# A change to a kernel

A Trainium2 kernel in Tile for eight cores. Each change is traced through the code before it is run; then its result is given, and at the end why.

## The inputs

From the reference program:

~~~python
kernel_name = 'mk_seq_postln_d1_jaxref_r8_fe7d10'
~~~

The reference program's inputs, by name, type and shape, before any split over the cores:

~~~text
L0_attn_x: bfloat16 [2, 1024, 128]
L0_attn_W_in: bfloat16 [128, 512]
L0_attn_conv_w: bfloat16 [256, 1, 4]
L0_attn_conv_b: bfloat16 [256]
L0_attn_W_x: bfloat16 [256, 32]
L0_attn_W_dt: bfloat16 [256, 256]
L0_attn_b_dt: bfloat16 [256]
L0_attn_A_log: bfloat16 [16]
L0_attn_D: bfloat16 [256]
L0_attn_W_out: bfloat16 [256, 128]
L0_ffn_w_g: bfloat16 [128, 8]
L0_ffn_c_fc: bfloat16 [8, 128, 512]
L0_ffn_c_proj: bfloat16 [8, 512, 128]
~~~

## The kernel

This version passes the check below.

~~~python
import contextlib
import concourse.bass as bass
import concourse.tile as tile
from concourse import mybir
A = mybir.AluOpType
F = mybir.ActivationFunctionType
ET = mybir.EngineType
AX = mybir.AxisListType
bf = mybir.dt.bfloat16
f32 = mybir.dt.float32
u32 = mybir.dt.uint32
G8 = [list(range(8))]
NQ = 2
T = 1024 // NQ
H = T // 2
CAP = 640.0
LN_EPS = 1e-5
POOL_B = {0: (1, 4, 5), 1: (1, 3, 5)}
CARRY = (2, 3, 4)
def input_shard_spec():
    return {
        "L0_attn_x": ("core_a", None, None),
        "L0_attn_W_dt": (None, ("core_b", "hbm")),
        "L0_attn_b_dt": (("core_b", "hbm"),),
    }
def kernel(tc, ins, outs):
    nc = tc.nc
    v, s, pl, pe, sp = nc.vector, nc.scalar, nc.gpsimd, nc.tensor, nc.sync
    x, W_in, conv_w, conv_b = (ins["L0_attn_" + k] for k in ("x", "W_in", "conv_w", "conv_b"))
    W_x, W_dt, b_dt, A_log = (ins["L0_attn_" + k] for k in ("W_x", "W_dt", "b_dt", "A_log"))
    Dp, W_out = ins["L0_attn_D"], ins["L0_attn_W_out"]
    w_g, c_fc, c_proj = ins["L0_ffn_w_g"], ins["L0_ffn_c_fc"], ins["L0_ffn_c_proj"]
    out = outs[0]
    with (
        tc.sbuf_pool(name="c", bufs=1) as c,
        tc.sbuf_pool(name="w", bufs=2) as w,
        tc.psum_pool(name="ps", bufs=1) as ps_,
    ):
        def P(tag, shape, dt_=f32, name=None):
            return ps_.tile(shape, dt_, tag=tag, name=name or tag, bufs={"r": 3, "m": 1, "y": 1, "e": 2, "f": 1}[tag])
        wu = c.tile([128, 256], bf, name="wu")
        v.memset(wu[:], 0.0)
        xt = [c.tile([128, 4, 128], bf, name=f"xt{q}") for q in range(NQ)]
        cwb = c.tile([128, 2, 128, 4], bf, name="cwb")
        Wi = c.tile([128, 256], bf, name="Wi")
        sp.dma_start(out=xt[0][:], in_=x[0, 0:T, :].rearrange("(p j) d -> p j d", j=4))
        cwf = conv_w[:].rearrange("c o k -> o (c k)")
        for m in range(2):
            s.dma_start(out=cwb[:, m].rearrange("p c k -> p (c k)"), in_=cwf[:, 512 * m:512 * m + 512].to_broadcast([128, 512]))
        sp.dma_start(out=Wi[:], in_=W_in[:, 0:256])
        sp.dma_start(out=xt[1][:], in_=x[0, T:2 * T, :].rearrange("(p j) d -> p j d", j=4))
        s.preload_act_table_set("silu_and_others")
        cb = c.tile([128, 2], bf, name="cb")
        s.dma_start(out=cb[:], in_=conv_b[:].rearrange("(m p) -> p m", p=128))
        Wd = c.tile([128, 2, 64], bf, name="Wd")
        sp.dma_start(out=Wd[:], in_=W_dt[:].rearrange("(m p) n -> p m n", p=128))
        Wx = c.tile([128, 2, 32], bf, name="Wx")
        sp.dma_start(out=Wx[:], in_=W_x[:].rearrange("(m p) n -> p m n", p=128))
        bd = c.tile([128, 1], bf, name="bd")
        for h in range(2):
            sp.dma_start(out=bd[64 * h:64 * h + 64, :], in_=b_dt[:].unsqueeze(1))
        Al = c.tile([16, 1], bf, name="Al")
        sp.dma_start(out=Al[:], in_=A_log[:].unsqueeze(1))
        Dt = c.tile([128, 2], bf, name="Dt")
        sp.dma_start(out=Dt[:], in_=Dp[:].rearrange("(m p) -> p m", p=128))
        Wf = c.tile([128, 8, 512], bf, name="Wf")
        sp.dma_start(out=Wf[:], in_=c_fc[:].rearrange("e p h -> p e h"))
        Wo = c.tile([128, 4, 128], bf, name="Wo")
        wg = c.tile([128, 8], bf, name="wg")
        Wp = c.tile([128, 8, 4, 128], bf, name="Wp")
        xow = [c.tile([128, 128], bf, name=f"xow{q}") for q in range(NQ)]
        def late_loads():
            sp.dma_start(out=Wp[:], in_=c_proj[:].rearrange("e (p k) d -> p e k d", k=4))
            for h in range(2):
                sp.dma_start(out=Wo[64 * h:64 * h + 64], in_=W_out[:].rearrange("(g p) d -> p g d", p=64))
        pid_v = v.partition_id()
        pid_p = pl.partition_id()
        g_v = v.snap(pid_v % 4)
        b4_v = v.snap((pid_v // 4) * 4)
        g_p = pl.snap(pid_p % 4)
        ones = c.tile([128, 512], bf, name="ones")
        pl.memset(ones[:], 1.0)
        E = c.tile([128, 384], bf, name="E")
        pl.affine_select(E[:], ones[:, 0:384], [[-1, 384]], A.is_equal, 0.0, base=128, channel_multiplier=1)
        ident = E[:, 128:256]
        rep = c.tile([128, 2, 8, 8, 16], bf, name="rep")
        R16 = c.tile([16, 8, 16], bf, name="R16")
        bs = c.tile([128, 8, 64], bf, name="bs")
        bs0 = c.tile([128, 8, 64], bf, name="bs0")
        T3 = c.tile([128, 4, 128], bf, name="T3")
        M8 = c.tile([128, 8, 128], bf, name="M8")
        FB = c.tile([128, 128], bf, name="FB")
        io8 = c.tile([128, 8], u32, name="io8")
        nhalf = c.tile([128, 1], f32, name="nhalf")
        hf = c.tile([128, 1], f32, name="hf")
        ygz = [c.tile([128, 8, 64], bf, name=f"yg{q}") for q in range(NQ)]
        Wk = c.tile([128, 4, 256], bf, name="Wk")
        WBC = c.tile([128, 2, 2, 8, 16], bf, name="WBC")
        sel = c.tile([128, 2, 64], bf, name="sel")
        selD = c.tile([128, 2, 64], bf, name="selD")
        wz = c.tile([128, 64], bf, name="wz")
        Ap = c.tile([128, 1], f32, name="Ap")
        bdf = c.tile([128, 1], f32, name="bdf")
        nbd = c.tile([128, 1], f32, name="nbd")
        c30 = c.tile([128, 1], f32, name="c30")
        eps = c.tile([128, 1], f32, name="eps")
        Apos = c.tile([128, 1], f32, name="Apos")
        xT = c.tile([128, 3 + 1024], bf, name="xT")
        xc = [c.tile([128, 2, T], bf, name=f"xc{q}") for q in range(NQ)]
        zs = c.tile([128, NQ, H], bf, name="zs")
        cbd = c.tile([128, 2, 128], bf, name="cbd")
        Br = [c.tile([128, T], bf, name=f"Br{q}") for q in range(NQ)]
        Cr = [c.tile([128, T], bf, name=f"Cr{q}") for q in range(NQ)]
        dt = [c.tile([128, H], bf, name=f"dt{q}") for q in range(NQ)]
        du = [c.tile([128, H], bf, name=f"du{q}") for q in range(NQ)]
        us = [c.tile([128, 8, 2, H], bf, name=f"us{q}") for q in range(NQ)]
        def warm(n, tag="e", N=256):
            d = P(tag, [128, 512], name="warm")
            for _ in range(n):
                pe.matmul(d[:, 0:N], wu[:, 0:128], wu[:, 0:N], start=True, stop=True)
        def conv_weights(m):
            v.tensor_tensor(Wk[:, :, 128 * m:128 * m + 128].rearrange("p k c -> p c k"), cwb[:, m],
                            Wi[:, 128 * m:128 * m + 128].unsqueeze(2).to_broadcast([128, 128, 4]), A.mult)
        def transpose_x(q):
            tp = P("fy"[q], [128, T], bf, name="tp")
            for j in range(4):
                pe.transpose(tp[:, 128 * j:128 * j + 128], xt[q][:, j, :], ident)
            dst = xT[:, 3 + q * T:3 + (q + 1) * T].rearrange("d (p j) -> d j p", j=4)
            src = tp[:].rearrange("d (j p) -> d j p", j=4)
            if q == 0:
                s.activation(dst, src, F.Copy)
            else:
                v.tensor_copy(dst, src)
        def conv(q):
            for m in range(2):
                ps = P("r", [128, T], name="xcp")
                for k in range(4):
                    pe.matmul(ps[:], Wk[:, k, 128 * m:128 * m + 128], xT[:, q * T + k:q * T + k + T], start=k == 0, stop=False)
                pe.matmul(ps[:], cbd[:, m, :], ones[:], start=False, stop=True)
                s.activation(xc[q][:, m, :], ps[:], F.Silu)
        def conv0():
            for m in range(2):
                for c0, c1 in ((0, H), (H, T)):
                    ps = P("r", [128, T], name="xcp")
                    for k in range(4):
                        pe.matmul(ps[:, c0:c1], Wk[:, k, 128 * m:128 * m + 128], xT[:, k + c0:k + c1], start=k == 0, stop=k == 3)
                    s.activation(xc[0][:, m, c0:c1], ps[:, c0:c1], F.Silu, bias=cb[:, m:m + 1])
        def zgate():
            ps = P("f", [128, NQ, H], name="zp")
            for q in range(NQ):
                for h in range(2):
                    pe.matmul(ps[64 * h:64 * h + 64, q, :], wz[:], xT[:, 3 + q * T + h * H:3 + q * T + (h + 1) * H], start=True, stop=True)
            s.activation(zs[:].rearrange("p q t -> p (q t)"), ps[:].rearrange("p q t -> p (q t)"), F.Silu)
        dtp, up, ex, eL = {}, {}, {}, {}
        def delta_mm(q):
            dtp[q] = P("e", [128, H], name="dtp")
            up[q] = P("e", [128, H], name="up")
            for m in range(2):
                for h in range(2):
                    pe.matmul(dtp[q][64 * h:64 * h + 64, :], Wd[:, m, :], xc[q][:, m, h * H:(h + 1) * H], start=m == 0, stop=m == 1)
            xm = w.tile([128, H], f32, tag="xm", name="xm")
            ex[q] = w.tile([128, H], f32, tag="ex", name="ex")
            if q == 0:
                v.tensor_scalar(xm[:], dtp[q][:], bdf[:], 30.0, A.add, A.min)
                s.activation(ex[q][:], xm[:], F.Exp)
            else:
                s.activation(xm[:], dtp[q][:], F.Relu, bias=nbd[:], scale=-1.0)
                s.activation(ex[q][:], xm[:], F.Exp, bias=c30[:], scale=-1.0)
        def up_mm(q):
            for m in range(2):
                for h in range(2):
                    pe.matmul(up[q][64 * h:64 * h + 64, :], sel[:, m, :], xc[q][:, m, h * H:(h + 1) * H], start=m == 0, stop=m == 1)
        def delta_ln(q):
            eL[q] = w.tile([128, H], f32, tag="L", name="L")
            s.activation(eL[q][:], ex[q][:], F.Ln, bias=1.0)
        def delta_dt(q):
            v.scalar_tensor_tensor(dt[q][:], dtp[q][:], bdf[:], eL[q][:], A.add, A.max)
        def delta_du(q):
            v.tensor_tensor(du[q][:], up[q][:], dt[q][:], A.mult)
        def u_dma(q, js):
            for j in js:
                for h in range(2):
                    k = 64 * h + 8 * j
                    sp.dma_start(out=us[q][:, j, h, :], in_=du[q][k:k + 8, :].unsqueeze(1).to_broadcast([8, 16, H]))
        def bc(q, a):
            dst = (Br, Cr)[a][q]
            ps = P("fm"[a], [128, T], name="bcp")
            for m in range(2):
                pe.matmul(ps[:], WBC[:, m, a].rearrange("p c n -> p (c n)"), xc[q][:, m, :], start=m == 0, stop=m == 1)
            s.activation(dst[:], ps[:], F.Copy)
        at, bt, ht, hct = {}, {}, {}, {}
        yps = {}
        def rep_mm(src, j):
            ps = P("r", [128, T], name="rp")
            for h in range(2):
                pe.matmul(ps[:, h * H:(h + 1) * H], rep[:, h, j].rearrange("k c n -> k (c n)"), src[:], start=True, stop=True)
            return ps
        def rep_a(q, j):
            act_a(q, j, rep_mm(dt[q], j))
        def act_a(q, j, ps):
            at[q, j] = w.tile([128, T], f32, tag="a", name="a", bufs=12)
            s.activation(at[q, j][:], ps[:], F.Exp, scale=Ap[:])
        def rep_u(q, j):
            ps = rep_mm(du[q], j)
            s.activation(us[q][:, j].rearrange("p h t -> p (h t)"), ps[:], F.Copy)
        def emit_b(q, j, src=None):
            t = w.tile([128, T], bf, tag="b", name="b", bufs=8)
            if src is None:
                src = us[q][:, j].rearrange("p h t -> p (h t)")
            (pl if j in POOL_B[q] else v).tensor_tensor(t[:], src, Br[q][:], A.mult)
            bt[q, j] = t
        def emit_scan(q, j):
            t = w.tile([128, T], bf, tag="h", name="hh", bufs=10)
            init = 0.0 if q == 0 or j in CARRY else ht[q - 1, j][:, T - 1:T]
            v.tensor_tensor_scan(t[:], at[q, j][:], bt[q, j][:], init, A.mult, A.add)
            ht[q, j] = t
        def carry(j):
            s.activation(bt[1, j][:, 0:1], ht[0, j][:, T - 1:T], F.Identity, scale=at[1, j][:, 0:1], bias=bt[1, j][:, 0:1])
        def emit_hc(q, j, eng=None):
            t = w.tile([128, T], bf, tag="hc", name="hc", bufs=8)
            (eng or pl).tensor_tensor(t[:], ht[q, j][:], Cr[q][:], A.mult)
            hct[q, j] = t
        def emit_y(q, j):
            if j == 0:
                yps[q] = P("y", [128, H], name="y")
                for m in range(2):
                    for h in range(2):
                        pe.matmul(yps[q][64 * h:64 * h + 64, :], selD[:, m, :], xc[q][:, m, h * H:(h + 1) * H], start=m == 0, stop=False)
            for h in range(2):
                pe.matmul(yps[q][64 * h:64 * h + 64, :], bs[:, j, :], hct[q, j][:, h * H:(h + 1) * H], start=False, stop=j == 7)
        ya = [c.tile([128, 8, 64], bf, name=f"ya{q}") for q in range(NQ)]
        ca = [c.tile([128, 8, 16], bf, name=f"ca{q}") for q in range(NQ)]
        oa = [c.tile([128, 8, 128], bf, name=f"oa{q}") for q in range(NQ)]
        X = {}
        def gate_y(q):
            v.tensor_tensor(ygz[q][:, bass.ds(b4_v, 4), :], yps[q][:].rearrange("p (t s) -> p s t", s=4),
                            zs[:, q, :].rearrange("p (t s) -> p s t", s=4), A.mult)
        def exchange_y(q):
            n = X["cc"].remote_dma_broadcast_einops(ya[q][:], ygz[q][:], remote_sem=X["cc"].sems[q], rearrange="R p S f -> S p R f")
            X["cc"].wait_inc(X["cc"].sems[q], n, acquire=[ya[q][:]])
        def ln_stats(src):
            st = w.tile([128, 6], f32, tag="st", name="st")
            v.bn_stats(st[:], src)
            mv = w.tile([128, 2], f32, tag="mv", name="mv")
            v.bn_aggr(mv[:], st[:])
            rs = w.tile([128, 1], f32, tag="rs", name="rs")
            ve = w.tile([128, 1], f32, tag="ve", name="ve")
            v.tensor_scalar(ve[:], mv[:, 1:2], LN_EPS, None, A.add)
            pl.tensor_tensor(rs[:], ve[:], nhalf[:], A.pow)
            return mv, rs
        def ln_stats_act(q, src):
            st = w.tile([128, 6], f32, tag="st", name="st")
            v.bn_stats(st[:], src)
            if q == 0:
                emit_b(1, 6)
            mv = w.tile([128, 2], f32, tag="mv", name="mv")
            v.bn_aggr(mv[:], st[:])
            rs = w.tile([128, 1], f32, tag="rs", name="rs")
            if q == 0:
                lv = w.tile([128, 1], f32, tag="lv", name="lv")
                s.activation(lv[:], mv[:, 1:2], F.Ln, bias=eps[:])
                s.activation(nmean[:], mv[:, 0:1], F.Copy, scale=-1.0)
                s.activation(rs[:], lv[:], F.Exp, scale=-0.5)
            else:
                s.activation(rs[:], mv[:, 1:2], F.Abs_reciprocal_sqrt, bias=eps[:])
            return mv, rs
        xb = [c.tile([128, 128], bf, name=f"xb{q}") for q in range(NQ)]
        oh = [c.tile([128, 2, 8], bf, name=f"oh{q}") for q in range(NQ)]
        ohp = c.tile([128, NQ, 2, 8], f32, name="ohp")
        pw = [c.tile([128, 2], f32, name=f"pw{q}") for q in range(NQ)]
        xT1 = [c.tile([128, 128], bf, name=f"xT1_{q}") for q in range(NQ)]
        tk, nms, cen = {}, {}, {}
        nmean = c.tile([128, 1], f32, name="nmean")
        def tokens_r(q):
            tk[q] = P("m", [128, 128], name="po")
            pe.matmul(tk[q][:], ident, xow[q][:], start=True, stop=False)
        def tokens_a(q):
            po = tk[q]
            for r in range(8):
                for h in range(2):
                    hs = slice(64 * h, 64 * h + 64)
                    pe.matmul(po[hs, :], ya[q][hs, r, :], Wo[hs, r % 4, :], start=False, stop=r == 7)
            if q == 0:
                rp7 = rep_mm(dt[1], 7)
                emit_scan(1, 2)
            tk[q] = (po,) + ln_stats_act(q, po[:])
            if q == 1:
                cen[q] = w.tile([128, 128], bf, tag="cen", name="cen")
                v.tensor_scalar(cen[q][:], po[:], tk[q][1][:, 0:1], None, A.subtract)
            if q == 0:
                nms["rp7"] = rp7
        def tokens_b(q):
            sx, mv, rs = tk[q]
            if q == NQ - 1:
                dg = w.tile([128, 128], bf, tag="dg", name="dg")
                v.tensor_scalar(dg[:], ident, rs[:], None, A.mult)
                tp = P("y", [128, 128], name="tp1")
                pe.matmul(tp[:], cen[q][:], dg[:], start=True, stop=True)
                pl.tensor_scalar(xb[q][:], cen[q][:], rs[:], None, A.mult)
                tk[q] = tp
                return
            else:
                nm = w.tile([128, 1], f32, tag="nm", name="nm")
                s.activation(nm[:], nmean[:], F.Copy, scale=rs[:])
                s.activation(xb[q][:], sx[:], F.Identity, bias=nm[:], scale=rs[:])
                act_a(1, 7, nms["rp7"])
            tp = P("f", [128, 128], bf, name="tp1")
            pe.transpose(tp[:], xb[q][:], ident)
            tk[q] = tp
        def tokens_c(q):
            if q == NQ - 1:
                v.tensor_copy(xT1[q][:], tk[q][:])
            else:
                s.activation(xT1[q][:], tk[q][:], F.Copy)
        gt = {}
        def gate_l(q):
            lp = gt[q] = P("m", [128, 8], name="lp")
            pe.matmul(lp[:], xT1[q][:], wg[:], start=True, stop=True)
        def gate_max(q):
            tv = gt[q, "v"] = w.tile([128, 8], f32, tag="tv", name="tv")
            v.max(tv[:], gt[q][:])
        def gate_ix(q):
            tv = gt[q, "v"]
            ti = gt[q, "i"] = w.tile([128, 8], u32, tag="ti", name="ti")
            v.max_index(ti[:], tv[:], gt[q][:])
            d = w.tile([128, 1], f32, tag="d", name="d")
            v.tensor_tensor(d[:], tv[:, 0:1], tv[:, 1:2], A.subtract)
            tk[q] = d
        def gate_oh(q):
            v.tensor_tensor(oh[q][:], io8[:].unsqueeze(1).to_broadcast([128, 2, 8]),
                            gt[q, "i"][:, 0:2].unsqueeze(2).to_broadcast([128, 2, 8]), A.is_equal)
        def gate_t(q):
            t = w.tile([128, 1], f32, tag="t", name="t")
            s.activation(t[:], tk[q][:], F.Tanh, scale=0.5)
            tk[q] = t
        def gate_b(q):
            if q == 0:
                for k in range(2):
                    s.activation(pw[q][:, k:k + 1], tk[q][:], F.Identity, bias=hf[:], scale=0.5 - k)
                for k in range(2):
                    s.activation(ohp[:, q, k, :], oh[q][:, k, :], F.Copy, scale=pw[q][:, k:k + 1])
                return
            for k in range(2):
                v.tensor_scalar(pw[q][:, k:k + 1], tk[q][:], 0.5 - k, 0.5, A.mult, A.add)
            v.tensor_tensor(ohp[:, q], oh[q][:], pw[q][:].unsqueeze(2).to_broadcast([128, 2, 8]), A.mult)
        def ffn(q, tags, sizes, after):
            ggs = {}
            eo = {}
            def fc(e):
                split = q == 1 and e in (0, 7)
                pss = []
                for k in range(4):
                    if k == 0 or (k == 2 and (q, e) == (1, 0)):
                        pss.append(P("m" if (q, e) == (1, 2) else "r", [128, 4, 128], name="fp"))
                    pe.matmul(pss[-1][:, k, :], Wf[:, e].rearrange("d (p k) -> d k p", k=4)[:, k, :], xT1[q][:], start=True, stop=True)
                if split:
                    ggs[e] = []
                    for i in range(2):
                        gh = w.tile([128, 2, 128], bf, tag="gh", name="gh", bufs=4)
                        s.activation(gh[:], pss[i % len(pss)][:, 2 * i:2 * i + 2, :], F.Gelu)
                        ggs[e] += [gh[:, 0, :], gh[:, 1, :]]
                else:
                    gg = w.tile([128, 4, 128], bf, tag="gg", name="gg", bufs=5)
                    s.activation(gg[:], pss[0][:], F.Gelu)
                    ggs[e] = [gg[:, k, :] for k in range(4)]
            first = [sum(sizes[:i]) for i in range(len(sizes))]
            def proj(e):
                i = max(i for i in range(len(sizes)) if first[i] <= e)
                if e == first[i]:
                    eo[i] = P(tags[i], [128, sizes[i], 128], name="eo")
                for k in range(4):
                    pe.matmul(eo[i][:, e - first[i], :], ggs[e][k], Wp[:, e, k, :], start=k == 0, stop=k == 3)
            after(-1, eo)
            ahead = 3 + q
            for e in range(ahead):
                fc(e)
                if e == 1 - q:
                    after(-0.7, eo)
            after(-0.5, eo)
            for e in range(8):
                if e + ahead < 8:
                    fc(e + ahead)
                after(e - 0.25, eo)
                proj(e)
                after(e, eo)
            return eo
        def exchange_oh(q):
            n = X["cc"].remote_dma_broadcast_einops(ca[q][:], oh[q][:].rearrange("p k e -> p (k e)"),
                                                    remote_sem=X["cc"].sems[2 + q], repeat="R p f -> S p R f")
            X["cc"].wait_inc(X["cc"].sems[2 + q], n, acquire=[ca[q][:]])
        cnt = {}
        csum = c.tile([128, 2, 16], bf, name="csum")
        def count(q2):
            if q2 == 0:
                cnt["b"] = P("f", [128, NQ, 2, 8], name="base")
            base = cnt["b"]
            first = q2 == 0
            def add(o, m, src, stop=False):
                nonlocal first
                pe.matmul(o, m, src, start=first, stop=stop)
                first = False
            def flat(q):
                return base[:, q].rearrange("p k e -> p (k e)")
            all_ = ones[:, 0:128]
            for r in range(8):
                add(flat(q2), M8[:, r, :], ca[q2][:, r, :])
            if q2 == 1:
                add(flat(0), FB[:], csum[:, 0, :])
                for g in range(2):
                    add(base[:, :, 1, :], all_, csum[:, g, 0:8].unsqueeze(1).to_broadcast([128, NQ, 8]), stop=g == 1)
            else:
                for r in range(8):
                    add(flat(1), all_ if r < 4 else FB[:], ca[q2][:, r, :])
                for r in range(8):
                    add(base[:, :, 1, :], all_, ca[q2][:, r, 0:8].unsqueeze(1).to_broadcast([128, NQ, 8]))
            return base
        def weights():
            base = count(1)
            kw = w.tile([128, 2, 8], f32, tag="kw", name="kw")
            v.scalar_tensor_tensor(kw[:], base[:, 1], CAP, ohp[:, 1], A.is_lt, A.mult)
            k0 = w.tile([128, 2, 8], f32, tag="k0", name="k0")
            v.scalar_tensor_tensor(k0[:], base[:, 0], CAP, oh[0][:], A.is_lt, A.mult)
            wq = w.tile([128, 8], f32, tag="wq", name="wq")
            v.tensor_tensor(wq[:], kw[:, 0, :], kw[:, 1, :], A.add)
            keep = w.tile([128, 2], f32, tag="keep", name="keep")
            v.tensor_reduce(keep[:], k0[:], AX.X, A.add)
            return wq, keep
        S0 = {}
        so0 = c.tile([128, 128], f32, name="so0")
        def choices0(k, e0):
            if e0 == 0:
                S0["mk", k] = c.tile([128, 8, 128], bf, name=f"mk{k}")
            v.tensor_tensor(S0["mk", k][:, e0:e0 + 2, :], S0["eo"][e0 // 2][:],
                            ohp[:, 0, k, e0:e0 + 2].unsqueeze(2).to_broadcast([128, 2, 128]), A.mult)
        def choices_mm(k, e0, n):
            if (k, e0) == (0, 0):
                S0["s"] = P("e", [128, 2, 128], name="S0")
            S0[k] = S0["s"][:, k, :]
            for e in range(e0, e0 + n):
                pe.matmul(S0[k], ident, S0["mk", k][:, e, :], start=k + e == 0, stop=k == 1 and e == 7)
        def finish(q, so_, mv, rs):
            ob = c.tile([128, 128], bf, name=f"ob{q}")
            v.tensor_scalar(ob[:], so_[:], mv[:, 0:1], rs[:], A.subtract, A.mult)
            dst = out[:, q * T:(q + 1) * T, :].rearrange("b (p g) d -> p b (g d)", g=4)
            parts = [slice(0, 64), slice(64, 128)] if q else [slice(0, 128)]
            got = []
            for i, p in enumerate(parts):
                sem = X["cc"].sems[4 + q + i]
                got.append((sem, X["cc"].remote_dma_broadcast_einops(oa[q][p], ob[p], remote_sem=sem, repeat="R p f -> S p R f")))
            for i, p in enumerate(parts):
                X["cc"].wait_inc(*got[i], acquire=[oa[q][p]])
                (pl if q and not i else sp).dma_start(out=dst[p], in_=oa[q][p].rearrange("p (b g) d -> p b (g d)", b=2))
        with tc.manual_schedule(engines={ET.Activation, ET.PE, ET.DVE, ET.Pool, ET.SP}):
            v.memset(xT[:, 0:3], 0.0)
            v.memset(c30[:], 30.0)
            v.memset(eps[:], LN_EPS)
            warm(9)
            transpose_x(0)
            warm(3)
            for m in range(2):
                conv_weights(m)
            v.tensor_copy(R16[:], ident[0:16, 0:16].unsqueeze(1).to_broadcast([16, 8, 16]))
            for m in range(2):
                v.tensor_copy(sel[:, m, :], E[:, bass.ds(g_v * 64 + (128 - 128 * m), 64)])
            for m in range(2):
                v.tensor_copy(WBC[:, m], Wx[:, m, :].rearrange("p (a n) -> p a n", a=2).unsqueeze(2).to_broadcast([128, 2, 8, 16]))
            for m in range(2):
                v.tensor_scalar(cbd[:, m, :], ident, cb[:, m:m + 1], None, A.mult)
            v.tensor_copy(bdf[:], bd[:])
            v.tensor_scalar(nbd[:], bd[:], -1.0, 30.0, A.mult, A.add)
            conv0()
            transpose_x(1)
            for h in range(2):
                r = slice(64 * h, 64 * h + 64)
                pl.tensor_copy(rep[r, h].rearrange("k j c n -> k (j c) n"),
                               ident[r, 64 * h:64 * h + 64].unsqueeze(2).to_broadcast([64, 64, 16]))
                pl.memset(rep[r, 1 - h], 0.0)
            pl.affine_select(bs0[:], ones[:].rearrange("p (j k) -> p j k", j=8), [[128, 8], [-16, 64]], A.is_ge, 0.0,
                             base=0, channel_multiplier=1)
            pl.affine_select(bs[:], bs0[:], [[-128, 8], [16, 64]], A.is_ge, 0.0, base=15, channel_multiplier=-1)
            pl.iota(io8[:], [[1, 8]], base=0, channel_multiplier=0)
            pl.memset(T3[:, 0, :], 0.0)
            for k, op in ((1, A.is_gt), (2, A.is_ge)):
                pl.affine_select(T3[:, k, :], ones[:, 0:128], [[1, 128]], op, 0.0, base=0, channel_multiplier=-1)
            pl.memset(T3[:, 3, :], 1.0)
            pl.memset(nhalf[:], -0.5)
            pl.memset(hf[:], 0.5)
            for q in range(NQ):
                pl.memset(ygz[q][:], 0.0)
            for q in range(NQ):
                pl.tensor_copy(xow[q][:], xt[q][:, bass.ds(g_p, 1), :].rearrange("p o d -> p (o d)"))
            def masks():
                for r in range(8):
                    k = pl.snap((pid_p + (7 - r)) // 8 + pid_p // 4)
                    pl.tensor_copy(M8[:, r, :], T3[:, bass.ds(k + (r < 4), 1), :].rearrange("p o t -> p (o t)"))
                pl.tensor_copy(FB[:], T3[:, bass.ds((pid_p // 4) * 3, 1), :].rearrange("p o t -> p (o t)"))
            s.preload_act_table_set("natural_log_exp_and_others")
            delta_mm(0)
            Aps = P("m", [128, 512], name="Aps")
            pe.matmul(Aps[:, 0:1], R16[:].rearrange("k c n -> k (c n)"), Al[:], start=True, stop=True)
            s.activation(Apos[:], Aps[:, 0:1], F.Exp)
            delta_ln(0)
            bc(0, 0)
            up_mm(0)
            warm(9, "y")
            for m in range(2):
                v.tensor_scalar(selD[:, m, :], sel[:, m, :], Dt[:, m:m + 1], None, A.mult)
            delta_dt(0)
            v.tensor_scalar(Ap[:], Apos[:], -1.0, None, A.mult)
            delta_du(0)
            u_dma(0, range(2, 8))
            late_loads()
            rep_a(0, 0)
            b00 = w.tile([128, T], bf, tag="b", name="b", bufs=8)
            for h, tag in ((0, "r"), (1, "y")):
                ps = P(tag, [128, H], name="rp")
                pe.matmul(ps[:], rep[:, h, 0].rearrange("k c n -> k (c n)"), du[0][:], start=True, stop=True)
                v.tensor_tensor(b00[:, h * H:(h + 1) * H], ps[:], Br[0][:, h * H:(h + 1) * H], A.mult)
            bt[0, 0] = b00
            rep_u(0, 1)
            rep_a(0, 1)
            bc(0, 1)
            xs = contextlib.ExitStack()
            X["cc"] = xs.enter_context(tc.collective(replica_groups=G8, sems=7, shared_outs=[t[:] for t in ya + ca + oa]))
            pl.dma_start(out=wz[:], in_=W_in[:, bass.ds(g_p * 64 + 256, 64)])
            masks()
            emit_b(0, 1)
            pl.dma_start(out=wg[:], in_=w_g[:, :])
            emit_scan(0, 0)
            emit_hc(0, 0)
            for j in range(2, 7):
                rep_a(0, j)
            s.preload_act_table_set("silu_and_others")
            conv(1)
            zgate()
            s.preload_act_table_set("natural_log_exp_and_others")
            emit_scan(0, 1)
            emit_b(0, 2)
            emit_b(0, 3)
            emit_hc(0, 1)
            emit_b(0, 4)
            emit_b(0, 5)
            emit_scan(0, 2)
            emit_hc(0, 2)
            emit_y(0, 0)
            emit_scan(0, 3)
            emit_hc(0, 3)
            emit_y(0, 1)
            emit_scan(0, 4)
            emit_b(0, 6)
            delta_mm(1)
            delta_ln(1)
            rep_a(0, 7)
            up_mm(1)
            warm(6, "m")
            emit_hc(0, 4)
            bc(1, 0)
            emit_y(0, 2)
            emit_scan(0, 5)
            emit_hc(0, 5)
            emit_y(0, 3)
            warm(5, "m")
            emit_scan(0, 6)
            emit_hc(0, 6)
            emit_b(0, 7)
            delta_dt(1)
            delta_du(1)
            u_dma(1, range(3, 8))
            rep_a(1, 0)
            rep_u(1, 0)
            rep_u(1, 1)
            rep_a(1, 1)
            emit_scan(0, 7)
            emit_hc(0, 7)
            emit_b(1, 0)
            emit_b(1, 1)
            emit_scan(1, 0)
            rep_u(1, 2)
            bc(1, 1)
            emit_y(0, 4)
            emit_y(0, 5)
            emit_y(0, 6)
            emit_y(0, 7)
            rep_a(1, 2)
            emit_b(1, 3)
            emit_b(1, 2)
            rep_a(1, 3)
            carry(2)
            rep_a(1, 4)
            rep_a(1, 5)
            carry(3)
            gate_y(0)
            exchange_y(0)
            emit_hc(1, 0)
            emit_scan(1, 1)
            emit_b(1, 4)
            emit_b(1, 5)
            rep_a(1, 6)
            carry(4)
            tokens_r(0)
            tokens_a(0)
            warm(8, "e")
            emit_y(1, 0)
            emit_hc(1, 1)
            tokens_b(0)
            warm(4, "e")
            tokens_c(0)
            s.preload_act_table_set("gelu_and_others")
            emit_scan(1, 3)
            emit_b(1, 7)
            emit_hc(1, 2)
            emit_hc(1, 3)
            def after0(e, eo):
                if e == -1:
                    gate_l(0)
                    emit_scan(1, 4)
                    emit_scan(1, 5)
                    gate_max(0)
                    emit_hc(1, 4)
                    emit_scan(1, 6)
                    gate_ix(0)
                    gate_oh(0)
                    emit_hc(1, 5)
                    exchange_oh(0)
                    emit_hc(1, 6)
                    emit_scan(1, 7)
                    emit_hc(1, 7, v)
                if e == -0.5:
                    emit_y(1, 1)
                    emit_y(1, 2)
                    warm(2, "f")
                if e == 0:
                    gate_t(0)
                    gate_b(0)
                if e == 0:
                    emit_y(1, 3)
                if e == 2:
                    emit_y(1, 4)
                    emit_y(1, 5)
                if e == 2.75:
                    emit_y(1, 6)
                    emit_y(1, 7)
                    S0["eo"] = eo
                    choices0(0, 0)
                    gate_y(1)
                    exchange_y(1)
            ffn(0, "eerr", (2, 2, 2, 2), after0)
            s.preload_act_table_set("abs_reciprocal_sqrt_and_small")
            choices0(1, 0)
            choices0(0, 2)
            choices0(1, 2)
            choices0(0, 4)
            choices0(1, 4)
            choices0(0, 6)
            tokens_r(1)
            tokens_a(1)
            count(0)
            choices_mm(0, 0, 4)
            choices_mm(1, 0, 4)
            s.preload_act_table_set("gelu_and_others")
            tokens_b(1)
            choices_mm(0, 4, 4)
            choices_mm(1, 4, 2)
            choices0(1, 6)
            choices_mm(1, 6, 2)
            tokens_c(1)
            wts = {}
            def after(e, eo):
                if e == -1:
                    gate_l(1)
                    gate_max(1)
                    gate_ix(1)
                    gate_oh(1)
                    exchange_oh(1)
                if e == -0.7:
                    gate_t(1)
                if e == -0.5:
                    gate_b(1)
                    with nc.allow_low_precision("counts of at most 4"):
                        v.tensor_reduce(csum[:], ca[1][:].rearrange("p (g r) f -> p g f r", g=2), AX.X, A.add)
                if e == 0:
                    wts["w"] = weights()
            eo1 = ffn(1, "yefrr", (2, 2, 2, 1, 1), after)
            wq, keep = wts["w"]
            mup = [c.tile([128, n, 128], bf, name=f"mu{i}") for i, n in enumerate((2, 2, 2, 1, 1))]
            mus = [mup[e // 2][:, e % 2, :] if e < 6 else mup[e - 3][:, 0, :] for e in range(8)]
            def mul(i):
                v.tensor_tensor(mup[i][:], eo1[i][:], wq[:, 2 * i:2 * i + 2].unsqueeze(2).to_broadcast([128, 2, 128]), A.mult)
            def mu1(e):
                v.tensor_scalar(mus[e], eo1[e - 3][:, 0, :], wq[:, e:e + 1], None, A.mult)
            def rstd(mv):
                rs = w.tile([128, 1], f32, tag="rs", name="rs")
                s.activation(rs[:], mv[:, 1:2], F.Abs_reciprocal_sqrt, bias=eps[:])
                return rs
            s.preload_act_table_set("abs_reciprocal_sqrt_and_small")
            t = w.tile([128, 128], f32, tag="t0", name="t0")
            mv, st = {}, {}
            for q in range(NQ):
                st[q] = w.tile([128, 6], f32, tag="st", name="st")
                mv[q] = w.tile([128, 2], f32, tag="mv", name="mv")
            v.scalar_tensor_tensor(t[:], S0[0], keep[:, 0:1], xb[0][:], A.mult, A.add)
            mul(0)
            v.scalar_tensor_tensor(so0[:], S0[1], keep[:, 1:2], t[:], A.mult, A.add)
            v.bn_stats(st[0][:], so0[:])
            mul(1)
            v.bn_aggr(mv[0][:], st[0][:])
            rs0 = w.tile([128, 1], f32, tag="rs", name="rs")
            ve = w.tile([128, 1], f32, tag="ve", name="ve")
            pl.tensor_scalar(ve[:], mv[0][:, 1:2], LN_EPS, None, A.add)
            pl.tensor_tensor(rs0[:], ve[:], nhalf[:], A.pow)
            mul(2)
            mu1(6)
            mu1(7)
            finish(0, so0, mv[0], rs0)
            so1 = P("m", [128, 128], name="so")
            pe.matmul(so1[:], ident, xb[1][:], start=True, stop=False)
            for e in range(8):
                pe.matmul(so1[:], ident, mus[e], start=False, stop=e == 7)
            v.bn_stats(st[1][:], so1[:])
            v.bn_aggr(mv[1][:], st[1][:])
            rs1 = rstd(mv[1])
            finish(1, so1, mv[1], rs1)
            xs.close()
~~~

## The check

Each version is built for the chip and then run in the instruction-level simulator with its race detector on. The run must end, and the outputs must be finite and agree with the reference within bounds. A version can fail by a data race, a semaphore race, a deadlock, NaN or inf, wrong values, a read of memory that it has not written, or a refusal by the build. The simulator fills memory that was never written with NaN and refuses most reads of bytes that still belong to an earlier tile. Tile gives a tile its slot at its first write; tiles of one tag take their slots in the order in which the code first writes them, while other ready work may be reordered; a deadlock over slots is found when the kernel is built.

## Change 1, to the kernel above

~~~diff
--- before.py
+++ after.py
@@ -15,7 +15,7 @@
 H = T // 2
 CAP = 640.0
 LN_EPS = 1e-5
-POOL_B = {0: (1, 4, 5), 1: (1, 3, 5)}
+POOL_B = {0: (1, 4, 5), 1: (2, 3, 5)}
 CARRY = (2, 3, 4)
 def input_shard_spec():
     return {
@@ -573,8 +573,9 @@
             emit_scan(0, 7)
             emit_hc(0, 7)
             emit_b(1, 0)
+            emit_scan(1, 0)
             emit_b(1, 1)
-            emit_scan(1, 0)
+            emit_b(1, 2)
             rep_u(1, 2)
             bc(1, 1)
             emit_y(0, 4)
@@ -583,7 +584,6 @@
             emit_y(0, 7)
             rep_a(1, 2)
             emit_b(1, 3)
-            emit_b(1, 2)
             rep_a(1, 3)
             carry(2)
             rep_a(1, 4)
@@ -637,6 +637,8 @@
                 if e == 2:
                     emit_y(1, 4)
                     emit_y(1, 5)
+                if e == 6:
+                    tokens_r(1)
                 if e == 2.75:
                     emit_y(1, 6)
                     emit_y(1, 7)
@@ -652,7 +654,6 @@
             choices0(0, 4)
             choices0(1, 4)
             choices0(0, 6)
-            tokens_r(1)
             tokens_a(1)
             count(0)
             choices_mm(0, 0, 4)
~~~

### Trace

1. The hunks, in order.
 - `POOL_B[1]` goes from (1, 3, 5) to (2, 3, 5): b(1,1) moves to VectorE, b(1,2) to GpSimd. Operands are `us[1]`, `Br[1]` and tag "b" (bufs 8), all SBUF.
 - `emit_scan(1, 0)` moves ahead of `emit_b(1, 1)`, and `emit_b(1, 2)` is added ahead of `rep_u(1, 2)`.
 - The old `emit_b(1, 2)` after `emit_b(1, 3)` goes.
 - `tokens_r(1)` is called in `after0` at e == 6: PSUM tag "m" (bufs 1), reading `ident` and `xow[1]`.
 - The old `tokens_r(1)` before `tokens_a(1)` goes.

2. Engine legality of the swap. `(pl if j in POOL_B[q] else v).tensor_tensor(t[:], src, Br[q][:], A.mult)` reads bf16 SBUF of shape [128, 512] and writes the same. The Trainium skill's PSUM page bars GpSimd from PSUM; none is present here. Both engines may run it.

3. Does the scan move break a read? `emit_scan(1, 0)` needs at(1,0) from `rep_a(1, 0)`, bt(1,0) from `emit_b(1, 0)`, and ht(0,0) column 511 because 0 is not in CARRY. All three are issued above it. On tag "h" eight tiles belong to q = 0, so this is the ninth of 10 slots. It closes there.

4. Slots of tag "b". b00 and b(0,1) to b(0,7) are eight tiles. The new order is (1,0), (1,1), (1,2), (1,3). Tile (1,2) is the eleventh and takes a slot from an early q = 0 tile such as (0,2), whose reader `emit_scan(0, 2)` was issued much earlier. Tile (1,1) on VectorE follows the scan of (1,0), which does not depend on it. No wait cycle forms.

5. Who writes the source of b(1,1)? `us[1][:, 1]` is written by `rep_u(1, 1)`, issued before `emit_b(1, 0)`. `Br[1]` comes from `bc(1, 0)`, earlier still. Ordered.

6. Who writes the source of b(1,2)? With `src` None, the line takes `us[q][:, j].rearrange("p h t -> p (h t)")`, that is `us[1][:, 2]`, 512 bf16 per partition. Candidates:
 - `u_dma(1, range(3, 8))` runs j = 3 first, 5 in the middle, 7 last; j = 2 is not among them.
 - `rep_u(1, 0)` and `rep_u(1, 1)` write planes 0 and 1.
 - `u_dma(0, range(2, 8))` writes `us[0]`, a separate tile.
 - `rep_u(1, 2)` writes plane 2 by `s.activation(us[q][:, j]..., ps[:], F.Copy)`.
 Only the last one covers it. The changed order is `emit_b(1, 1)`, `emit_b(1, 2)`, `rep_u(1, 2)`.

7. Could the dependency still come out as write then read? Tile derives dependencies from the order in which instructions are issued. The GpSimd read is recorded first, with no earlier writer of plane 2; the ScalarE write then becomes a write after read and waits for the multiply. So the read is forced ahead of the write, rather than merely racing with it. No memset of `us` appears, and pool "c" has one slot per name, so plane 2 holds nothing written. The old place, after `rep_u(1, 2)`, had the writer above it.

8. Consequence: the source of bt(1,2) is NaN fill. It would continue through `carry(2)`, `emit_scan(1, 2)`, `emit_hc(1, 2)` and `emit_y(1, 2)`, if execution gets that far.

9. `carry(2)`: at(1,2) is from `rep_a(1, 2)`, before it; bt(1,2) exists by then. Its order holds.

10. `tokens_r(1)` at e == 6. `after(e, eo)` is called with e = 0 to 7, so the branch fires once. Tag "m" last held `lp` from `gate_l(0)`, read by `gate_max(0)` and `gate_ix(0)` at e = -1. In `ffn(0)` the fp tiles use "m" only for (q, e) == (1, 2), and eo uses "e" and "r". Nothing takes "m" before `tokens_a(1)`. The start=True matmul opens its group alone in that bank, so later matmuls with start=False add to it. `xow[1]` was written early by GpSimd, and `tk[1]` is not overwritten in between. Closed.

11. Weighing: the token move and scan move hold. The read of `us[1][:, 2]` ahead of its sole writer is certain on every schedule. The forecast is a read of memory never written, with NaN on the way as its other possible appearance.

Verdict before the run: it reads memory that it has not written, or goes out of bounds (chance of passing: 3 in 100).

### Result

The version read memory that it had not written, or went out of bounds.

~~~text
concourse.bass_interp.WorkerFailure: Worker process crashed during simulation: 1 (exit code 1), 2 (exit code 1), 3 (exit code 1), 4 (exit code 1), 5 (exit code 1), 6 (exit code 1), 7 (exit code 1), 8 (exit code 1)
Worker 1 raised RuntimeError: Attempt to read data for sbuf tensor us1_180 (id: 62) accessed memory that's uninitialized
(The other workers' errors are in this exception's `raised`, and on stderr.)
~~~

## Trying a fix

Steps 6 and 7 found it: the message's `us1_180` is `us[1]`, whose plane 2 the moved `emit_b(1, 2)` reads before its only writer, `rep_u(1, 2)`. Workers 1 to 8 all crashed; the printed error is worker 1's. The multiply must follow that copy, so the two calls swap.

~~~diff
--- before.py
+++ after.py
@@ -576,6 +576,6 @@
             emit_scan(1, 0)
             emit_b(1, 1)
+            rep_u(1, 2)
             emit_b(1, 2)
-            rep_u(1, 2)
             bc(1, 1)
             emit_y(0, 4)
~~~

With `rep_u(1, 2)` first, the GpSimd multiply waits for the ScalarE copy of plane 2. The other b sources of q = 1 already have their writers above them. The b tiles keep the order (1,1), (1,2), (1,3), and (1,2) is still the eleventh over 8 slots. `carry(2)` stays later. The early `tokens_r(1)` takes the one "m" slot after `gate_ix(0)` has read it, which is the remaining, small risk. Chance of passing: 93 in 100.

The patched version passed the check.

The run confirms that the patched program passes the check; it was not run on a chip. The patch cures the fault and orders no more than the data needs. It gives up only a multiply issued ahead of its copy, which was never valid; the rest of the change stays. The place after `bc(1, 1)` would also put the read below its writer, but no run tested it.

## Why change 1 failed

Tile takes dependencies from the order in which the code issues instructions. A read issued above the only writer of its bytes has no write of them to wait for, and the later copy becomes a write after read. Before the change, `emit_b(1, 2)` stood below `rep_u(1, 2)`, and that order alone protected the line.

The output on a chip could not be trusted: the code makes b(1,2) from whatever the bytes held, and it feeds `emit_scan(1, 2)` and the output.

The trace in hindsight. Steps 6 and 7 decided it: they listed the writers plane by plane and then read the direction of the dependency from the issue order. The message names the tile and not the plane; the listing supplies the plane.

The count in step 4 holds: eight tiles of q = 0, then (1,0), (1,1), (1,2) make eleven, and with 8 slots the last follows the third, (0,2).

The patched version keeps the `POOL_B` swap, the earlier scan and the moved `tokens_r(1)`, so the doubts closed in steps 2 to 5, 9 and 10 stay closed under the check.

To carry over. When a read is moved up past instructions that may write its source tile, list the writers of that tile part by part and confirm that every part read has the write that it needs issued earlier.
